# A change to a kernel

A Trainium2 kernel in raw Bass. Each change is traced through the code before it is run; then its result is given, and at the end why.

## The inputs

From the reference program:

~~~python
kernel_name = 'mk_vit_tower_postln_d1_tok_img1024_r4_1ee1a2'
~~~

The reference program's inputs, by name, type and shape:

~~~text
x: float32 [64, 3, 96, 96]
L0_tok_W: float32 [256, 768]
L0_tok_b: float32 [256]
L0_tok_cls_token: float32 [1, 1, 256]
L0_tok_pos_enc: float32 [1, 37, 256]
L0_attn_W_in: float32 [1024, 256]
L0_attn_conv_w: float32 [512, 1, 4]
L0_attn_conv_b: float32 [512]
L0_attn_W_x: float32 [33, 512]
L0_attn_W_dt: float32 [512, 1]
L0_attn_b_dt: float32 [512]
L0_attn_A_log: float32 [512, 16]
L0_attn_D_param: float32 [512]
L0_attn_W_out: float32 [256, 512]
L0_ffn_gate_w: float32 [32, 256]
L0_ffn_expert_gate: float32 [32, 128, 256]
L0_ffn_expert_up: float32 [32, 128, 256]
L0_ffn_expert_down: float32 [32, 256, 128]
L0_ffn_shared_gate_w: float32 [128, 256]
L0_ffn_shared_up_w: float32 [128, 256]
L0_ffn_shared_down_w: float32 [256, 128]
~~~

## The kernel

This version passes the check below. Parts that the changes do not touch are left out, as marked.

~~~python
from contextlib import ExitStack
import concourse.bass as bass
from concourse import mybir
F32 = mybir.dt.float32
BF16 = mybir.dt.bfloat16
ALU = mybir.AluOpType
ACT = mybir.ActivationFunctionType
AX = mybir.AxisListType
P = 128
IMAGES, CHANNELS, SIDE, PATCH = 64, 3, 96, 16
GRID = SIDE // PATCH
PATCHES = GRID * GRID
TOKENS = PATCHES + 1
FEATS = CHANNELS * PATCH * PATCH
DM, DI, STATES, TAPS = 256, 512, 16, 4
EXPERTS, TOPK, GROUPS, TOPG, HID = 32, 8, 8, 4, 128
PER_GROUP = EXPERTS // GROUPS
TI = 6
TILES = -(-IMAGES // TI)
N = TI * TOKENS
NP = TI * PATCHES
KF, KM, KI = FEATS // P, DM // P, DI // P
FIRST_IMAGES = IMAGES - (TILES - 1) * TI
PADT = TOKENS + TAPS - 1
ROWS = 2 * STATES
SPLIT = 3 * ROWS
GCOLS = 4 * P
WCOLS = GCOLS + DM
PAIRS = EXPERTS // 2
EARLY = 2
ROUNDS = 4
SETS = 3
SCANS = STATES // ROUNDS
POOL_READ = 1
AHEAD_BC = [(3,), (4,), (5, 6)]
AHEAD_DECAY = [(2, 3), (4,), (5,)]
FIRST, SECOND, LAST_BUT_ONE, LAST = (-1, 1), (-1, 2), (ROUNDS, 0), (ROUNDS, 1)
def pair_no(p, k):
    return EARLY + SETS * p + k
def is_first(p, k):
    return isinstance(p, int) and (p, k) == FIRST
def weight_set(p, k):
    return SETS if is_first(p, k) else k
def uses(t, p, k):
    return t if is_first(p, k) else (ROUNDS + 1) * t + p + (1 if k == 2 else 0)
def images(t):
    return FIRST_IMAGES if isinstance(t, int) and t == 0 else TI
def width(t):
    return TOKENS * images(t)
def half(t):
    return width(t) // 2
def chunks(t, buffer, size=TOKENS):
    n = buffer.shape[1] // TI // size
    return buffer[:, 0:n * size * images(t)].rearrange("p (c n) -> p c n", c=n)
EPS = 1e-5
SMALL = 2.0 ** -11
def build(nc, x, w_tok, b_tok, cls_tok, pos, w_in, conv_w, conv_b, w_x, w_dt, b_dt, a_log, d_par, w_out,
          gate_w, experts, shared, out):
    with ExitStack() as ctx:
        def sb(name, shape, dt=F32):
            return ctx.enter_context(nc.sbuf_tensor(name, shape, dt))
        def ps(name):
            return ctx.enter_context(nc.psum_tensor(name, [P, 512], F32))
        def sem(name):
            return ctx.enter_context(nc.semaphore(name))
# ... lines 66 to 102 left out
        du = sb("du", [P, KI * N])
        bc_rows = sb("bc_rows", [SPLIT, N], BF16)
        w_rows = sb("w_rows", [SPLIT, N], BF16)
        rest = sb("rest", [SPLIT, N])
# ... lines 107 to 126 left out
        ex = sb("ex", [N // 2, 2, EXPERTS])
        score = sb("score", [N // 2, 2, EXPERTS])
        gsum = sb("gsum", [N // 2, 2, GROUPS + 8 - TOPG])
        gtop = sb("gtop", [N // 2, 2, 8])
        glist = sb("glist", [N // 2, 2, 8])
        gleft = sb("gleft", [N // 2, 2, GROUPS + 8 - TOPG])
        gmask = sb("gmask", [N // 2, 2, GROUPS])
        masked = sb("masked", [N // 2, 2, EXPERTS])
        etop = sb("etop", [N // 2, 2, 8])
        eleft = sb("eleft", [N // 2, 2, EXPERTS])
        wsel = sb("wsel", [N // 2, 2, EXPERTS])
        wsum = sb("wsum", [N // 2, 2])
        winv = sb("winv", [N // 2, 2])
        w3 = sb("w3", [N // 2, 2, 3, EXPERTS])
        expertw = [sb(f"expertw{k}", [P, 2, WCOLS]) for k in range(SETS + 1)]
        tanh_g = sb("tanh_g", [P, 2 * N])
        act_g = sb("act_g", [P, 2 * N])
        hid = [sb(f"hid{k}", [P, 2 * N]) for k in range(SETS)]
        spread_w = [sb(f"spread_w{k}", [P, 2 * N]) for k in range(SETS)]
        hidw = [sb(f"hidw{k}", [P, 2 * N]) for k in range(SETS)]
        tanh_s = sb("tanh_s", [P, N])
        act_s = sb("act_s", [P, N])
        hid_s = sb("hid_s", [P, N])
        Y = [ps("Y0"), ps("Y1")]
        GU = [ps("GU0"), ps("GU1")]
        BC = [ps("BC0"), ps("BC1")]
        O = ps("O")
        W = ps("W")
        def two(t, bank):
            return bank[:, 0:2 * width(t)].rearrange("p (c n) -> p c n", c=2)
        tokw_in = sem("tokw_in")
        embed_in = sem("embed_in")
        mixer_in = sem("mixer_in")
        later_in = sem("later_in")
        ident_step = sem("ident_step")
        cleared = sem("cleared")
        sel_step = sem("sel_step")
        aexp_done = sem("aexp_done")
        columns_done = sem("columns_done")
        posb_step = sem("posb_step")
        mixer_setup = sem("mixer_setup")
        patches_in = sem("patches_in")
        tok_done = sem("tok_done")
        h0_done = sem("h0_done")
        xz_done = sem("xz_done")
        xpad_done = sem("xpad_done")
        tap_done = sem("tap_done")
        conv_done = sem("conv_done")
        conv_tanh = sem("conv_tanh")
        z_tanh = sem("z_tanh")
        x2_done = sem("x2_done")
        z2_done = sem("z2_done")
        dt_done = sem("dt_done")
        rows_done = sem("rows_done")
        bc_split = sem("bc_split")
        w_split = sem("w_split")
        soft_step = sem("soft_step")
# ... lines 184 to 200 left out
        def norm_sems(of):
            return {n: sem(f"{of}_{n}") for n in ("sum", "mean", "centred", "squared", "var", "eps", "rough", "newton", "gate", "done")}
# ... lines 203 to 224 left out
        EMBED_LOADS = [(posb, pos), (tokb, b_tok), (clsb, cls_tok)]
        MIXER_LOADS = [(inw, w_in), (convw, conv_w), (convb, conv_b), (alog, a_log), (xw_raw, w_x), (dpar, d_par),
                       (dt_scale, w_dt), (dt_bias, b_dt)]
        LATER_LOADS = [(sharedw, shared), (outw, w_out), (gatew, gate_w)]
        CLEARED, SEL_STEPS = 3 + SCANS, 4
        CONV_OPS = KI * (TAPS - 1)
        SPLITS = 4
        ROUTE = 19
# ... lines 233 to 245 left out
        def pair_index(t, p, k):
            return PAIRS * t + pair_no(p, k)
        def set_credit(t, p, k):
            return pair_index(t, p, k) + (SETS if is_first(p, k) else 1)
        def normalise(eng, ops, no, sems, to):
            eng.wait_ge(sems["rough"], 2 * no + 2)
            ops.tensor_tensor(chunks(no, newton)[:, 0, :], var_eps[:, 0:width(no)], rough[:, 0:width(no)], ALU.mult).then_inc(sems["newton"], 1)
            eng.wait_ge(sems["newton"], 4 * no + 1)
            ops.tensor_tensor(chunks(no, newton)[:, 1, :], chunks(no, newton)[:, 0, :], rough[:, 0:width(no)], ALU.mult).then_inc(sems["newton"], 1)
            eng.wait_ge(sems["newton"], 4 * no + 2)
            eng.sem_inc(sems["gate"], 1)
            ops.tensor_scalar(chunks(no, newton)[:, 0, :], chunks(no, newton)[:, 1, :], -0.5, 1.5, ALU.mult, ALU.add).then_inc(sems["newton"], 1)
            eng.wait_ge(sems["newton"], 4 * no + 3)
            ops.tensor_tensor(rstd[:, 0:width(no)], chunks(no, newton)[:, 0, :], rough[:, 0:width(no)], ALU.mult).then_inc(sems["newton"], 1)
            eng.wait_ge(sems["newton"], 4 * no + 4)
            ops.tensor_tensor(chunks(no, to), chunks(no, centred), rstd[:, None, 0:width(no)].broadcast_to([P, KM, width(no)]),
                              ALU.mult).then_inc(sems["done"], 1)
        def dve_reads(i, p, k):
            return (SCANS - 1) * (ROUNDS * i + p) + k + (1 if k < POOL_READ else 0)
# ... lines 265 to 273 left out
            def load_weights(t, p, k):
                if not is_first(p, k):
                    early = isinstance(p, int) and (p < 0 or (p == 0 and k < 2))
                    sp.wait_ge(hidw_free, set_credit(t, p, k) - (1 if early else 0))
                elif not isinstance(t, int) or t > 0:
                    sp.wait_ge(hidw_free, PAIRS * (t - 1) + 1 + SETS)
                n = weight_set(p, k)
                sp.dma_start(expertw[n][:], experts[pair_no(p, k)]).then_inc(expertw_in[n], 16)
            def load_patches(t):
                sp.wait_ge(tok_done, t)
                sp.dma_start(chunks(t, patches, PATCHES), x[t]).then_inc(patches_in, 16)
            def send(t):
                sp.wait_ge(out_norm["done"], t + 1)
                sp.dma_start(out[t][:, :, 0:width(t)], chunks(t, outb)).then_inc(out_sent, 16)
# ... lines 288 to 312 left out
        def _(pool):
# ... lines 314 to 329 left out
            def weight(t, p, k):
                g = pair_index(t, p, k)
                pool.wait_ge(gu_free, 2 * g + 4)
                pool.wait_ge(wb_free, g + 2)
                pool.wait_ge(hidw_free, set_credit(t, p, k))
                nc.gpsimd.tensor_tensor(chunks(t, hidw[k]), chunks(t, hid[k]), chunks(t, spread_w[k]), ALU.mult).then_inc(weighted, 1)
            def reads(i, p, k):
                pool.wait_ge(decay_free, STATES * i + SCANS * p + k + 1 + SCANS)
                pool.wait_ge(bc_copied, STATES * i + SCANS * p + k + 3)
                nc.gpsimd.tensor_tensor(
                    chunks(i, read[k]), chunks(i, state[k]),
                    spread_bc[k][:, None, width(i):2 * width(i)].broadcast_to([P, KI, width(i)]),
                    ALU.mult).then_inc(pool_read, 1)
            def add_up(i, p, k):
                if k == POOL_READ:
                    pool.wait_ge(pool_read, ROUNDS * i + p + 1)
                else:
                    pool.wait_ge(read_done, dve_reads(i, p, k))
                pool.wait_ge(y_added, STATES * i + SCANS * p + k + SCANS)
                if k == 0:
                    pool.wait_ge(y_init, i + 1)
                nc.gpsimd.tensor_tensor(chunks(i, y), chunks(i, y), chunks(i, read[k]), ALU.add).then_inc(y_added, 1)
            def scans(i, mixer, experts):
                with pool.Fori(0, ROUNDS) as p:
                    for k in range(SETS):
                        if mixer:
                            if k == POOL_READ:
                                reads(i, p, k)
                            add_up(i, p, k)
                        if experts:
                            weight(i - 1, p, k)
                    if mixer:
                        add_up(i, p, SCANS - 1)
            def turn(i, end, old, nxt):
                t, n = i - 1, i + 1
                if old:
                    weight(t, *LAST_BUT_ONE)
                    weight(t, *LAST)
                if nxt:
                    pool.wait_ge(series_done, n + 1)
                    nc.gpsimd.tensor_tensor(chunks(n, small), chunks(n, small), chunks(n, series), ALU.mult).then_inc(product_done, 1)
                if end:
                    weight(i, *FIRST)
                    weight(i, *SECOND)
                if old:
                    pool.wait_ge(out_sent, 16 * (t + 1))
                    normalise(pool, nc.gpsimd, t, out_norm, outb)
            periods(pool, scans, turn)
        @block.tensor
        def _(pe):
            pe.sem_inc(hidw_free, SETS)
            pe.wait_ge(tokw_in, 16)
            def project_patches(i, m):
                pe.wait_ge(patches_in, 16 * (i + 1))
                for k in range(KF):
                    mm = nc.tensor.matmul(BC[0][:, m * PATCHES * images(i):(m + 1) * PATCHES * images(i)], tokw[:, k, m * P:(m + 1) * P],
                                          chunks(i, patches, PATCHES)[:, k, :], start=(k == 0), stop=(k == KF - 1))
                if m == KM - 1:
                    mm.then_inc(tok_done, 1)
            X_BANKS, Z_BANKS = (Y[1], BC[1]), (BC[0], Y[0])
            def project_in(i, first_chunk, banks):
                for c in range(KI):
                    for k in range(KM):
                        at = first_chunk + c
                        mm = nc.tensor.matmul(banks[c // 2][:, (c % 2) * width(i):(c % 2 + 1) * width(i)], inw[:, k, at * P:(at + 1) * P],
                                              chunks(i, h0)[:, k, :], start=(k == 0), stop=(k == KM - 1))
                    if c % 2:
                        mm.then_inc(xz_done, 1)
            def project_x(i):
                pe.wait_ge(x2_done, 2 * i + 2)
                pe.wait_ge(z2_done, 2 * i + 2)
                for c in range(KI):
                    mm = nc.tensor.matmul(BC[0][:, 0:width(i)], dtw[:, c, :], chunks(i, x2)[:, c, :], start=(c == 0), stop=(c == KI - 1))
                mm.then_inc(dt_done, 1)
                for c in range(KI):
                    mm = nc.tensor.matmul(BC[1][0:SPLIT, 0:width(i)], xw[:, c].rearrange("p a b -> p (a b)"), chunks(i, x2)[:, c, :],
                                          start=(c == 0), stop=(c == KI - 1))
                mm.then_inc(rows_done, 1)
            def products(t, bank, at, w, tokens):
                for k in range(KM):
                    mm = nc.tensor.matmul(bank[:, at:at + width(t)], w[:, k * P:(k + 1) * P], chunks(t, tokens)[:, k, :],
                                          start=(k == 0), stop=(k == KM - 1))
                return mm
            def shared_gate_up(t):
                for g in range(2):
                    mm = products(t, GU[g], 0, sharedw[:, 2 * g * P:], h1)
                mm.then_inc(shared_gu, 1)
            def shared_out(t):
                pe.wait_ge(shared_step, 2 * t + 2)
                for m in range(KM):
                    mm = nc.tensor.matmul(O[:, m * width(t):(m + 1) * width(t)], sharedw[:, (4 + m) * P:(5 + m) * P], hid_s[:, 0:width(t)],
                                          start=(m == 0), stop=False, skip_group_check=True)
            def spread(i, p, k):
                s, q = SCANS * p + k, k % 2
                pe.wait_ge(bc_copied, STATES * i + s + 1)
                for j in range(2):
                    mm = nc.tensor.matmul(BC[q][:, j * width(i):(j + 1) * width(i)], sel[:, STATES * j + s, :],
                                          bc_rows[:, 0:width(i)], start=True, stop=True)
                mm.then_inc(bc_done, 1)
            def gate_up(t, p, k):
                n = weight_set(p, k)
                pe.wait_ge(expertw_in[n], 16 * (uses(t, p, k) + 1))
                for j in range(2):
                    pe.wait_ge(gu_free, 2 * pair_index(t, p, k) + j + 1)
                    for g in range(2):
                        mm = products(t, GU[j], g * width(t), expertw[n][:, j, 2 * g * P:],
                                      h1 if isinstance(p, int) and p < 0 else h1_kept)
                    mm.then_inc(gu_done, 1)
            def spread_weights(t, p, k):
                pe.wait_ge(wb_free, pair_index(t, p, k) + 1)
                for j in range(2):
                    mm = nc.tensor.matmul(W[:, j * width(t):(j + 1) * width(t)], sel[:, 2 * pair_no(p, k) + j, :], w_rows[:, 0:width(t)],
                                          start=True, stop=True)
                mm.then_inc(wb_done, 1)
            def down(t, p, k):
                pe.wait_ge(weighted, pair_index(t, p, k) + SETS + 1)
                for j in range(2):
                    for c in range(KM):
                        mm = nc.tensor.matmul(O[:, c * width(t):(c + 1) * width(t)], expertw[weight_set(p, k)][:, j, GCOLS + c * P:GCOLS + (c + 1) * P],
                                              chunks(t, hidw[k])[:, j, :], start=False, stop=False, skip_group_check=True)
                mm.then_inc(hidw_free, 1)
            def mean(no, sems, source, bank):
                pe.wait_ge(sems["sum"], no + 1)
                for k in range(KM):
                    mm = nc.tensor.matmul(bank[:, 0:width(no)], averager[:], chunks(no, source)[:, k, :], start=(k == 0), stop=(k == KM - 1))
                mm.then_inc(sems["mean"], 1)
            def variance(no, sems, bank):
                pe.wait_ge(sems["squared"], no + 1)
                for k in range(KM):
                    mm = nc.tensor.matmul(bank[:, 0:width(no)], averager[:], chunks(no, squared)[:, k, :], start=(k == 0), stop=(k == KM - 1))
                mm.then_inc(sems["var"], 1)
            def project_out(i):
                pe.wait_ge(gated_done, 2 * i + 2)
                for m in range(KM):
                    for c in range(KI):
                        mm = nc.tensor.matmul(Y[0][:, m * width(i):(m + 1) * width(i)], outw[:, c, m * P:(m + 1) * P],
                                              chunks(i, gated)[:, c, :], start=(c == 0), stop=(c == KI - 1))
                mm.then_inc(outproj_done, 1)
            def logits(i):
                pe.wait_ge(mix_norm["done"], i + 1)
                for b in range(2):
                    for k in range(KM):
                        mm = nc.tensor.matmul(W[0:half(i), b * EXPERTS:(b + 1) * EXPERTS], chunks(i, h1)[:, k, b * half(i):(b + 1) * half(i)],
                                              gatew[:, k, :], start=(k == 0), stop=(k == KM - 1))
                mm.then_inc(logits_done, 1)
            def turn_weights(i):
                pe.wait_ge(route_step, ROUTE * (i + 1))
                for b in range(2):
                    mm = nc.tensor.transpose(W[0:SPLIT, b * half(i):(b + 1) * half(i)],
                                             w3[0:half(i), b].rearrange("p a e -> p (a e)"), ident[0:half(i), 0:half(i)])
                mm.then_inc(w3_turned, 1)
            def scans(i, mixer, experts):
                t = i - 1
                def one_round(p, first, final):
                    for k in range(SETS):
                        if experts:
                            gate_up(t, p, k)
                            if first and k == 0:
                                down(t, *FIRST)
                            spread_weights(t, p, k)
                        for ahead in AHEAD_BC[k]:
                            if mixer and not (final and ahead >= SCANS):
                                spread(i, p, ahead)
                        if experts:
                            down(t, *((p, k - 1) if k else SECOND if first else (p - 1, 2)))
# ... lines 495 to 500 left out
            def turn(i, end, old, nxt):
                t, n = i - 1, i + 1
                if old:
                    gate_up(t, *LAST_BUT_ONE)
                    spread_weights(t, *LAST_BUT_ONE)
                    down(t, ROUNDS - 1, 2)
                if end:
                    pe.wait_ge(bc_copied, STATES * (i + 1) + 2)
                if nxt:
                    project_patches(n, 0)
                if end:
                    project_out(i)
                if old:
                    down(t, *LAST_BUT_ONE)
                if end:
                    if old:
                        pe.wait_ge(wb_free, pair_index(t, *LAST_BUT_ONE) + 2)
                    mean(i, mix_norm, r1, W)
                if nxt:
                    project_patches(n, 1)
                if end:
                    variance(i, mix_norm, W)
                if old:
                    gate_up(t, *LAST)
                    if end:
                        pe.wait_ge(mix_norm["eps"], i + 1)
                    spread_weights(t, *LAST)
                if nxt:
                    if not end:
                        pe.wait_ge(mixer_in, 16 * len(MIXER_LOADS))
                    pe.wait_ge(h0_done, n + 1)
                    project_in(n, 0, X_BANKS)
                if end:
                    if old:
                        pe.wait_ge(wb_free, pair_index(t, *LAST) + 2)
                    logits(i)
                if old:
                    down(t, *LAST)
                if nxt:
                    project_in(n, KI, Z_BANKS)
                if old:
                    mean(t, out_norm, r2, O)
                if end:
                    shared_gate_up(i)
                if nxt:
                    if not end:
                        pe.wait_ge(mixer_setup, 1)
                        pe.wait_ge(sel_step, SEL_STEPS)
                    project_x(n)
                if old:
                    variance(t, out_norm, O)
                if end:
                    pe.wait_ge(shared_step, 2 * i + 2)
                    gate_up(i, *FIRST)
                    turn_weights(i)
                    if old:
                        pe.wait_ge(out_norm["eps"], t + 1)
                    shared_out(i)
                    gate_up(i, *SECOND)
                    pe.wait_ge(w_split, SPLITS * (i + 1))
                    spread_weights(i, *FIRST)
                if nxt:
                    pe.wait_ge(bc_split, SPLITS * (n + 1))
                    pe.wait_ge(soft_step, 3 * n + 1)
                    for k in range(SCANS - 1):
                        spread(n, 0, k)
                    if not end:
                        pe.wait_ge(later_in, 16 * len(LATER_LOADS))
                if end:
                    spread_weights(i, *SECOND)
            periods(pe, scans, turn)
        @block.scalar
        def _(act):
            act.wait_ge(mixer_in, 16 * len(MIXER_LOADS))
            nc.scalar.activation(aexp[:], alog[:], ACT.Exp).then_inc(aexp_done, 1)
            act.wait_ge(columns_done, 1)
            nc.scalar.activation(ln_small[:], small_col[:], ACT.Ln, bias=one_col[:]).then_inc(aexp_done, 1)
            act.wait_ge(cleared, CLEARED)
            act.sem_inc(bc_copied, 2)
            X_BANKS, Z_BANKS = (Y[1], BC[1]), (BC[0], Y[0])
            def read_x(i):
                for b in range(2):
                    act.wait_ge(xz_done, 4 * i + b + 1)
                    for c in range(2 * b, 2 * b + 2):
                        src = X_BANKS[b][:, (c % 2) * width(i):(c % 2 + 1) * width(i)]
                        nc.scalar.activation(xpad[:, c, 0:images(i), TAPS - 1:PADT], src.rearrange("p (a t) -> p a t", a=images(i)),
                                             ACT.Copy).then_inc(xpad_done, 1)
                        nc.scalar.activation(chunks(i, conv)[:, c, :], src, ACT.Identity, scale=convw[:, c, TAPS - 1:TAPS],
                                             bias=convb[:, c:c + 1]).then_inc(tap_done, 1)
            def tanh_z(i):
                for b in range(2):
                    act.wait_ge(xz_done, 4 * i + 3 + b)
                    nc.scalar.activation(chunks(i, half_tanh_z)[:, 2 * b:2 * b + 2, :], two(i, Z_BANKS[b]), ACT.Tanh,
                                         scale=0.5).then_inc(z_tanh, 1)
            def tanh_conv(i):
                for b in range(2):
                    act.wait_ge(conv_done, CONV_OPS * i + CONV_OPS // 2 * (b + 1))
                    nc.scalar.activation(chunks(i, half_tanh)[:, 2 * b:2 * b + 2, :], chunks(i, conv)[:, 2 * b:2 * b + 2, :], ACT.Tanh,
                                         scale=0.5).then_inc(conv_tanh, 1)
            def softplus_exp(i):
                act.wait_ge(dt_done, i + 1)
                for c in range(KI):
                    nc.scalar.activation(chunks(i, soft)[:, c, :], BC[0][:, 0:width(i)], ACT.Abs, scale=dt_scale[:, c:c + 1],
                                         bias=dt_bias[:, c:c + 1])
                    last = nc.scalar.activation(chunks(i, delta)[:, c, :], BC[0][:, 0:width(i)], ACT.Relu, scale=dt_scale[:, c:c + 1],
                                                bias=dt_bias[:, c:c + 1])
                last.then_inc(soft_step, 1)
                act.wait_ge(soft_step, 3 * i + 1)
                nc.scalar.activation(chunks(i, soft), chunks(i, soft), ACT.Exp, scale=-1.0).then_inc(soft_step, 1)
            def softplus_ln(i):
                act.wait_ge(small_done, i + 1)
                nc.scalar.activation(chunks(i, series), chunks(i, small), ACT.Identity, scale=-0.5, bias=one_col[:]).then_inc(series_done, 1)
                nc.scalar.activation(chunks(i, soft), chunks(i, soft), ACT.Ln, bias=one_col[:]).then_inc(soft_step, 1)
            def decays(i, p, k):
                s, k = SCANS * p + k, k % SCANS
                act.wait_ge(decay_free, STATES * i + s + 1)
                for c in range(KI):
                    last = nc.scalar.activation(
                        decay[k][:, c * width(i):(c + 1) * width(i)].rearrange("p (a t) -> p a t", t=TOKENS)[:, :, 1:TOKENS],
                        chunks(i, delta)[:, c, :].rearrange("p (a t) -> p a t", a=images(i))[:, :, 1:TOKENS],
                        ACT.Exp, scale=aneg[:, s, c:c + 1])
                last.then_inc(decay_done, 1)
            def copy_bc(i, p, k):
                s, q, k = SCANS * p + k, k % 2, k % SCANS
                act.wait_ge(bc_done, STATES * i + s + 1)
                act.wait_ge(y_added, STATES * i + s + 1)
                nc.scalar.activation(chunks(i, spread_bc[k]), two(i, BC[q]), ACT.Copy).then_inc(bc_copied, 1)
            def start_y(i):
                act.wait_ge(mixer_setup, 1)
                act.wait_ge(x2_done, 2 * i + 2)
                for c in range(KI):
                    last = nc.scalar.activation(chunks(i, y)[:, c, :], chunks(i, x2)[:, c, :], ACT.Copy,
                                                scale=half_d[:, c:c + 1])
                last.then_inc(y_init, 1)
            def gate_tanh(t, p, k):
                for j in range(2):
                    act.wait_ge(gu_done, 2 * pair_index(t, p, k) + j + 1)
                    nc.scalar.activation(chunks(t, tanh_g)[:, j, :], GU[j][:, 0:width(t)], ACT.Tanh, scale=0.5).then_inc(tanh_done, 1)
            def copy_weights(t, p, k):
                act.wait_ge(wb_done, pair_index(t, p, k) + 1)
                act.wait_ge(weighted, set_credit(t, p, k))
                nc.scalar.activation(chunks(t, spread_w[k]), two(t, W), ACT.Copy).then_inc(wb_free, 1)
            def pair(t, p, k):
                gate_tanh(t, p, k)
                copy_weights(t, p, k)
            def square(no, sems):
                act.wait_ge(sems["centred"], no + 1)
                nc.scalar.activation(chunks(no, squared), chunks(no, centred), ACT.Square).then_inc(sems["squared"], 1)
            def read_variance(no, sems, bank):
                act.wait_ge(sems["var"], no + 1)
                nc.scalar.activation(var_eps[:, 0:width(no)], bank[:, 0:width(no)], ACT.Identity, bias=eps_col[:]).then_inc(sems["eps"], 1)
            def rough_rstd(no, sems):
                act.wait_ge(sems["eps"], no + 1)
                nc.scalar.activation(rough[:, 0:width(no)], var_eps[:, 0:width(no)], ACT.Ln).then_inc(sems["rough"], 1)
                act.wait_ge(sems["rough"], 2 * no + 1)
                nc.scalar.activation(rough[:, 0:width(no)], rough[:, 0:width(no)], ACT.Exp, scale=-0.5).then_inc(sems["rough"], 1)
            def scans(i, mixer, experts):
                def one_round(p, final):
                    for k in range(SETS):
                        if experts:
                            pair(i - 1, p, k)
                        for ahead in AHEAD_DECAY[k]:
                            if mixer and not (final and ahead >= SCANS):
                                decays(i, p, ahead)
                        for ahead in AHEAD_BC[k]:
                            if mixer and not (final and ahead >= SCANS):
                                copy_bc(i, p, ahead)
                with act.Fori(0, ROUNDS - 1) as p:
                    one_round(p, False)
                one_round(ROUNDS - 1, True)
            def turn(i, end, old, nxt):
                t, n = i - 1, i + 1
                if old:
                    pair(t, *LAST_BUT_ONE)
                if end:
                    square(i, mix_norm)
                    nc.scalar.preload_act_table_set("natural_log_exp_and_others")
                    read_variance(i, mix_norm, W)
                    rough_rstd(i, mix_norm)
                if old:
                    pair(t, *LAST)
                if nxt:
                    read_x(n)
                if end:
                    act.wait_ge(logits_done, i + 1)
                    nc.scalar.activation(ex[0:half(i)], W[0:half(i), 0:2 * EXPERTS].rearrange("p (b e) -> p b e", b=2), ACT.Exp,
                                         scale=-1.0).then_inc(ex_done, 1)
                if nxt:
                    tanh_z(n)
                    tanh_conv(n)
                if end:
                    act.wait_ge(shared_gu, i + 1)
                    nc.scalar.activation(tanh_s[:, 0:width(i)], GU[0][:, 0:width(i)], ACT.Tanh, scale=0.5).then_inc(shared_tanh, 1)
                if old:
                    square(t, out_norm)
                if end:
                    nc.scalar.activation(chunks(i, h1_kept), chunks(i, h1), ACT.Copy).then_inc(h1_kept_done, 1)
                if nxt:
                    start_y(n)
                    softplus_exp(n)
                if old:
                    read_variance(t, out_norm, O)
                if end:
                    gate_tanh(i, *FIRST)
                nc.scalar.preload_act_table_set("natural_log_exp_and_others")
                if nxt:
                    softplus_ln(n)
                if old:
                    rough_rstd(t, out_norm)
                if end:
                    gate_tanh(i, *SECOND)
                    copy_weights(i, *FIRST)
                if nxt:
                    for k in range(SCANS - 1):
                        copy_bc(n, 0, k)
                    act.wait_ge(delta_done, n + 1)
                    decays(n, 0, 0)
                    decays(n, 0, 1)
                if end:
                    copy_weights(i, *SECOND)
            periods(act, scans, turn)
        @block.vector
        def _(dve):
# ... lines 724 to 732 left out
            for m in range(KM):
                nc.vector.tensor_scalar(posb[:, m, 0:1], posb[:, m, 0:1], clsb[:, m:m + 1], None, ALU.add)
                last = nc.vector.tensor_scalar(posb[:, m, 1:TOKENS], posb[:, m, 1:TOKENS], tokb[:, m:m + 1], None, ALU.add)
            last.then_inc(posb_step, 1)
            dve.wait_ge(posb_step, 1)
            dve.wait_ge(cleared, CLEARED)
            def set_up_mixer():
                dve.wait_ge(mixer_in, 16 * len(MIXER_LOADS))
                for part in range(3):
                    nc.vector.tensor_scalar(xw[:, :, part, :], xw_raw[:, :, 1:1 + ROWS], 0.5, None, ALU.mult)
                nc.vector.tensor_scalar(dtw[:], xw_raw[:, :, 0:1].broadcast_to([P, KI, P]), 0.5, None, ALU.mult)
                dve.wait_ge(aexp_done, 2)
                nc.vector.tensor_scalar(aneg[:].rearrange("p s c -> p c s"), aexp[:].rearrange("p (c s) -> p c s", c=KI),
                                        -1.0, None, ALU.mult)
                nc.vector.tensor_scalar(half_d[:], dpar[:], 0.5, None, ALU.mult).then_inc(mixer_setup, 1)
            def split(no, step, bank, rows):
                base = SPLITS * no
                nc.vector.tensor_copy(rows[:, 0:width(no)], bank[0:SPLIT, 0:width(no)]).then_inc(step, 1)
                dve.wait_ge(step, base + 1)
                nc.vector.tensor_tensor(rest[:, 0:width(no)], bank[0:SPLIT, 0:width(no)], rows[:, 0:width(no)], ALU.subtract).then_inc(step, 1)
                dve.wait_ge(step, base + 2)
                nc.vector.tensor_copy(mid[:, 0:width(no)], rest[:, 0:width(no)]).then_inc(step, 1)
                dve.wait_ge(step, base + 3)
                nc.vector.tensor_copy(rows[ROWS:2 * ROWS, 0:width(no)], mid[ROWS:2 * ROWS, 0:width(no)])
                nc.vector.tensor_tensor(rows[2 * ROWS:SPLIT, 0:width(no)], rest[2 * ROWS:SPLIT, 0:width(no)], mid[2 * ROWS:SPLIT, 0:width(no)],
                                        ALU.subtract).then_inc(step, 1)
            def tokens(i):
                dve.wait_ge(tok_done, i + 1)
                for m in range(KM):
                    h0m = chunks(i, h0)[:, m, :].rearrange("p (a t) -> p a t", a=images(i))
                    nc.vector.tensor_tensor(
                        h0m[:, :, 1:TOKENS], BC[0][:, m * PATCHES * images(i):(m + 1) * PATCHES * images(i)].rearrange("p (a t) -> p a t", a=images(i)),
                        posb[:, m:m + 1, 1:TOKENS].broadcast_to([P, images(i), PATCHES]), ALU.add)
                    last = nc.vector.tensor_copy(h0m[:, :, 0:1], posb[:, m:m + 1, 0:1].broadcast_to([P, images(i), 1]))
                last.then_inc(h0_done, 1)
            def convolve(i, b):
                for k in range(TAPS - 1):
                    for c in range(2 * b, 2 * b + 2):
                        if k == 0:
                            dve.wait_ge(xpad_done, KI * i + c + 1)
                            dve.wait_ge(tap_done, KI * i + c + 1)
                        else:
                            dve.wait_ge(conv_done, CONV_OPS * i + CONV_OPS // 2 * b + 2 * (k - 1) + c % 2 + 1)
                        convc = chunks(i, conv)[:, c, :].rearrange("p (a t) -> p a t", a=images(i))
                        nc.vector.scalar_tensor_tensor(convc, xpad[:, c, 0:images(i), k:k + TOKENS], convw[:, c, k:k + 1],
                                                       convc, ALU.mult, ALU.add).then_inc(conv_done, 1)
            def silu_z(i):
                for b in range(2):
                    dve.wait_ge(z_tanh, 2 * i + b + 1)
                    nc.vector.scalar_tensor_tensor(chunks(i, z2)[:, 2 * b:2 * b + 2, :], chunks(i, half_tanh_z)[:, 2 * b:2 * b + 2, :], 1.0,
                                                   two(i, (BC[0], Y[0])[b]), ALU.add, ALU.mult).then_inc(z2_done, 1)
            def silu_conv(i):
                for b in range(2):
                    dve.wait_ge(conv_tanh, 2 * i + b + 1)
                    nc.vector.scalar_tensor_tensor(chunks(i, x2)[:, 2 * b:2 * b + 2, :], chunks(i, half_tanh)[:, 2 * b:2 * b + 2, :], 1.0,
                                                   chunks(i, conv)[:, 2 * b:2 * b + 2, :], ALU.add, ALU.mult).then_inc(x2_done, 1)
            def softplus_small(i):
                dve.wait_ge(soft_step, 3 * i + 2)
                nc.vector.tensor_scalar(chunks(i, small), chunks(i, soft), SMALL, None, ALU.min).then_inc(small_done, 1)
            def softplus_sum(i):
                dve.wait_ge(soft_step, 3 * i + 3)
                nc.vector.scalar_tensor_tensor(chunks(i, soft), chunks(i, soft), ln_small[:], chunks(i, delta), ALU.max,
                                               ALU.add).then_inc(softplus_step, 1)
                dve.wait_ge(softplus_step, i + 1)
                dve.wait_ge(product_done, i + 1)
                nc.vector.scalar_tensor_tensor(chunks(i, delta), chunks(i, soft), ln_small[:], chunks(i, small), ALU.subtract,
                                               ALU.add).then_inc(delta_done, 1)
            def delta_x(i):
                dve.wait_ge(delta_done, i + 1)
                nc.vector.scalar_tensor_tensor(chunks(i, du), chunks(i, x2), 0.5, chunks(i, delta), ALU.mult, ALU.mult).then_inc(du_done, 1)
                dve.wait_ge(du_done, i + 1)
            def shared_expert(t):
                dve.wait_ge(shared_tanh, t + 1)
                nc.vector.scalar_tensor_tensor(act_s[:, 0:width(t)], tanh_s[:, 0:width(t)], 1.0, GU[0][:, 0:width(t)], ALU.add,
                                               ALU.mult).then_inc(shared_step, 1)
                dve.wait_ge(shared_step, 2 * t + 1)
                nc.vector.scalar_tensor_tensor(hid_s[:, 0:width(t)], act_s[:, 0:width(t)], 0.5, GU[1][:, 0:width(t)], ALU.mult,
                                               ALU.mult).then_inc(shared_step, 1)
            def drives(i, p, k):
                s, q, k = SCANS * p + k, k % 2, k % SCANS
                dve.wait_ge(bc_copied, STATES * i + s + 3)
                nc.vector.tensor_tensor(chunks(i, drive[q]), chunks(i, du),
                                        spread_bc[k][:, None, 0:width(i)].broadcast_to([P, KI, width(i)]),
                                        ALU.mult).then_inc(drive_done, 1)
            def scan(i, p, k):
                s, q, k = SCANS * p + k, k % 2, k % SCANS
                dve.wait_ge(decay_done, STATES * i + s + 1)
                dve.wait_ge(drive_done, STATES * i + s + 1)
                dve.wait_ge(y_added, STATES * i + s + 1)
                nc.vector.tensor_tensor_scan(state[k][:, 0:KI * width(i)], decay[k][:, 0:KI * width(i)],
                                             drive[q][:, 0:KI * width(i)], 0.0, ALU.mult, ALU.add).then_inc(decay_free, 1)
            def reads(i, p, k):
                dve.wait_ge(decay_free, STATES * i + SCANS * p + k + 1 + SCANS)
                nc.vector.tensor_tensor(
                    chunks(i, read[k]), chunks(i, state[k]),
                    spread_bc[k][:, None, width(i):2 * width(i)].broadcast_to([P, KI, width(i)]),
                    ALU.mult).then_inc(read_done, 1)
            def act_gate(t, p, k, j):
                dve.wait_ge(tanh_done, 2 * pair_index(t, p, k) + j + 1)
                nc.vector.scalar_tensor_tensor(chunks(t, act_g)[:, j, :], chunks(t, tanh_g)[:, j, :], 1.0, GU[j][:, 0:width(t)], ALU.add,
                                               ALU.mult).then_inc(act_done, 1)
            def times_up(t, p, k, j):
                dve.wait_ge(act_done, 2 * pair_index(t, p, k) + j + 1)
                if j == 0:
                    dve.wait_ge(weighted, set_credit(t, p, k))
                nc.vector.tensor_tensor(chunks(t, hid[k])[:, j, :], chunks(t, act_g)[:, j, :], GU[j][:, width(t):2 * width(t)], ALU.mult).then_inc(gu_free, 1)
            def hidden(t, p, k):
                for j in range(2):
                    act_gate(t, p, k, j)
                    times_up(t, p, k, j)
            def centre(no, sems, source, bank):
                dve.wait_ge(sems["mean"], no + 1)
                nc.vector.tensor_tensor(chunks(no, centred), chunks(no, source), bank[:, None, 0:width(no)].broadcast_to([P, KM, width(no)]),
                                        ALU.subtract).then_inc(sems["centred"], 1)
            def router(i):
                done = [0]
                def in_turn(ins):
                    done[0] += 1
                    ins.then_inc(route_step, 1)
                    dve.wait_ge(route_step, ROUTE * i + done[0])
                def gate():
                    dve.sem_inc(route_gate, 1)
                dve.wait_ge(ex_done, i + 1)
                in_turn(nc.vector.tensor_scalar(ex[0:half(i)], ex[0:half(i)], 1.0, None, ALU.add))
                in_turn(nc.vector.reciprocal(score[0:half(i)], ex[0:half(i)]))
                in_turn(nc.vector.tensor_reduce(gsum[0:half(i), :, 0:GROUPS],
                                                score[0:half(i)].rearrange("p b (g e) -> p b g e", g=GROUPS), AX.X, ALU.add))
                for b in range(2):
                    gate()
                    in_turn(nc.vector.max(gtop[0:half(i), b, :], gsum[0:half(i), b, :]))
                in_turn(nc.vector.tensor_copy(glist[0:half(i), :, 0:TOPG], gtop[0:half(i), :, 0:TOPG]))
                for b in range(2):
                    gate()
                    in_turn(nc.vector.match_replace(gleft[0:half(i), b, :], glist[0:half(i), b, :], gsum[0:half(i), b, :], -1.0))
                in_turn(nc.vector.tensor_scalar(gmask[0:half(i)], gleft[0:half(i), :, 0:GROUPS], -1.0, None, ALU.is_equal))
                in_turn(nc.vector.tensor_tensor(
                    masked[0:half(i)].rearrange("p b (g e) -> p b g e", g=GROUPS), score[0:half(i)].rearrange("p b (g e) -> p b g e", g=GROUPS),
                    gmask[0:half(i), :, :, None].broadcast_to([half(i), 2, GROUPS, PER_GROUP]), ALU.mult))
                for b in range(2):
                    gate()
                    in_turn(nc.vector.max(etop[0:half(i), b, :], masked[0:half(i), b, :]))
                for b in range(2):
                    gate()
                    in_turn(nc.vector.match_replace(eleft[0:half(i), b, :], etop[0:half(i), b, :], masked[0:half(i), b, :], -1.0))
                in_turn(nc.vector.scalar_tensor_tensor(wsel[0:half(i)], eleft[0:half(i)], -1.0, masked[0:half(i)], ALU.is_equal, ALU.mult))
                in_turn(nc.vector.tensor_reduce(wsum[0:half(i)], wsel[0:half(i)], AX.X, ALU.add))
                in_turn(nc.vector.tensor_scalar(wsum[0:half(i)], wsum[0:half(i)], 1e-12, None, ALU.max))
                in_turn(nc.vector.reciprocal(winv[0:half(i)], wsum[0:half(i)]))
                for b in range(2):
                    last = nc.vector.tensor_scalar(w3[0:half(i), b], wsel[0:half(i), b:b + 1, :].broadcast_to([half(i), 3, EXPERTS]),
                                                   winv[0:half(i), b:b + 1], 0.5, ALU.mult, ALU.mult)
                last.then_inc(route_step, 1)
                assert done[0] + 1 == ROUTE, done
            def scans(i, mixer, experts):
                t = i - 1
                def one_round(p, final):
                    for k in range(SETS):
                        if experts:
                            act_gate(t, p, k, 0)
                        if mixer:
                            if k == 1:
                                scan(i, p, 2)
                            else:
                                reads(i, p, (0, None, 3)[k])
                        if experts:
                            times_up(t, p, k, 0)
                            act_gate(t, p, k, 1)
                        if mixer and not (final and k == 2):
                            drives(i, p, (1, 3, 4)[k])
                        if experts:
                            times_up(t, p, k, 1)
                        if mixer:
                            if k == 0:
                                scan(i, p, 1)
                                drives(i, p, 2)
                            elif k == 1:
                                reads(i, p, 2)
                                scan(i, p, 3)
                            elif not final:
                                scan(i, p, 4)
                with dve.Fori(0, ROUNDS - 1) as p:
                    one_round(p, False)
                one_round(ROUNDS - 1, True)
            def turn(i, end, old, nxt):
                t, n = i - 1, i + 1
                if old:
                    hidden(t, *LAST_BUT_ONE)
                if end:
                    dve.wait_ge(y_added, STATES * (i + 1) + SCANS)
                    for b in range(2):
                        nc.vector.scalar_tensor_tensor(chunks(i, gated)[:, 2 * b:2 * b + 2, :], chunks(i, y)[:, 2 * b:2 * b + 2, :],
                                                       0.5, chunks(i, z2)[:, 2 * b:2 * b + 2, :], ALU.mult,
                                                       ALU.mult).then_inc(gated_done, 1)
                    dve.wait_ge(outproj_done, i + 1)
                    nc.vector.tensor_tensor(chunks(i, r1), two(i, Y[0]), chunks(i, h0), ALU.add).then_inc(mix_norm["sum"], 1)
                    centre(i, mix_norm, r1, W)
                if nxt:
                    tokens(n)
                    if not end:
                        set_up_mixer()
                if end:
                    normalise(dve, nc.vector, i, mix_norm, h1)
                if old:
                    hidden(t, *LAST)
                if nxt:
                    convolve(n, 0)
                if old:
                    dve.wait_ge(hidw_free, PAIRS * (t + 1) + SETS)
                    dve.wait_ge(h1_kept_done, t + 1)
                    nc.vector.tensor_tensor(chunks(t, r2), two(t, O), chunks(t, h1_kept), ALU.add).then_inc(out_norm["sum"], 1)
                if nxt:
                    convolve(n, 1)
                    silu_z(n)
                    silu_conv(n)
                if old:
                    dve.wait_ge(out_norm["sum"], t + 1)
                    centre(t, out_norm, r2, O)
                if end:
                    shared_expert(i)
                    router(i)
                if nxt:
                    softplus_small(n)
                if end:
                    hidden(i, *FIRST)
                    dve.wait_ge(w3_turned, i + 1)
                    split(i, w_split, W, w_rows)
                if nxt:
                    dve.wait_ge(rows_done, n + 1)
                    split(n, bc_split, BC[1], bc_rows)
                    softplus_sum(n)
                if end:
                    hidden(i, *SECOND)
                if nxt:
                    delta_x(n)
                    drives(n, 0, 0)
                    scan(n, 0, 0)
            periods(dve, scans, turn)
def kernel(**inputs):
    import numpy as _np
    import concourse.bacc as _bacc
    from concourse import mybir as _mybir
    from concourse.bass_utils import run_bass_kernel_spmd as _run
    a = {k: _np.asarray(v) for k, v in inputs.items()}
    def rows(w):
        w = w.reshape(w.shape[0] // P, P, *w.shape[1:])
        return w.transpose(1, 0, *range(2, w.ndim))
    x = _np.zeros((TILES * TI, CHANNELS, GRID, PATCH, GRID, PATCH), a["x"].dtype)
    rows_of = _np.r_[0:FIRST_IMAGES, TI:TILES * TI]
    x[rows_of] = a["x"].reshape(IMAGES, CHANNELS, GRID, PATCH, GRID, PATCH)
    x = x.reshape(TILES, TI, CHANNELS, GRID, PATCH, GRID, PATCH).transpose(0, 2, 4, 6, 1, 3, 5)
    x = x.reshape(TILES, KF, P, NP).transpose(0, 2, 1, 3)
    def expert(gate, up, down):
        e = gate.shape[0]
        g, u = (w.transpose(0, 2, 1).reshape(e, KM, P, HID).transpose(0, 2, 1, 3).reshape(e, P, KM * HID)
                for w in (gate, up))
        return _np.concatenate([g, u, down.transpose(0, 2, 1)], axis=2)
    experts = expert(a["L0_ffn_expert_gate"], a["L0_ffn_expert_up"], a["L0_ffn_expert_down"])
# ... lines 990 to 1011 left out
    for name, v in given.items():
        v = _np.ascontiguousarray(v)
        arrays[f"in_{name}_dram"] = v
        args.append(nc.dram_tensor(f"in_{name}_dram", v.shape, _mybir.dt.from_np(v.dtype), kind="ExternalInput").ap())
    args.append(nc.dram_tensor("out_dram", (TILES, P, KM, N), _mybir.dt.float32, kind="ExternalOutput").ap())
# ... lines 1017 to 1021 left out
~~~

## The check

Each version is built for the chip and then run in the instruction-level simulator with its race detector on. The run must end, and the outputs must be finite and agree with the reference within bounds. A version can fail by a data race, a semaphore race, a deadlock, NaN or inf, wrong values, a read of memory that it has not written, or a refusal by the build. The simulator fills memory that was never written with NaN and refuses most reads of bytes that still belong to an earlier tile. The race detector takes semaphore waits and drains, with what follows from them, as order. Queue order serves between TensorE's matmuls and transposes, except in the row-tile case below; on another engine it does not order a compute instruction's write after an earlier compute instruction's read, whatever the distance. It also counts as data races, when nothing orders them, two engines on one PSUM bank and 32-partition quadrant, reads included; two matmuls from different row tiles of one tiling mode into one bank and quadrant; and two Pool instructions in which different Q7 cores both read or both write the same 16 partitions, the cores being counted from each operand's start partition. A wait on an engine's compute instruction covers its earlier compute instructions. Most reads of SBUF or PSUM bytes last written under another tensor's name are refused, padding included.

## Change 1, to the kernel above

~~~diff
--- before.py
+++ after.py
@@ -152,6 +152,7 @@
         BC = [ps("BC0"), ps("BC1")]
         O = ps("O")
         W = ps("W")
+        X_BANKS, Z_BANKS = (Y[1], BC[1]), (Y[0], Y[1])
         def two(t, bank):
             return bank[:, 0:2 * width(t)].rearrange("p (c n) -> p c n", c=2)
         tokw_in = sem("tokw_in")
@@ -386,7 +387,6 @@
                                           chunks(i, patches, PATCHES)[:, k, :], start=(k == 0), stop=(k == KF - 1))
                 if m == KM - 1:
                     mm.then_inc(tok_done, 1)
-            X_BANKS, Z_BANKS = (Y[1], BC[1]), (BC[0], Y[0])
             def project_in(i, first_chunk, banks):
                 for c in range(KI):
                     for k in range(KM):
@@ -397,7 +397,6 @@
                         mm.then_inc(xz_done, 1)
             def project_x(i):
                 pe.wait_ge(x2_done, 2 * i + 2)
-                pe.wait_ge(z2_done, 2 * i + 2)
                 for c in range(KI):
                     mm = nc.tensor.matmul(BC[0][:, 0:width(i)], dtw[:, c, :], chunks(i, x2)[:, c, :], start=(c == 0), stop=(c == KI - 1))
                 mm.then_inc(dt_done, 1)
@@ -536,8 +535,6 @@
                     logits(i)
                 if old:
                     down(t, *LAST)
-                if nxt:
-                    project_in(n, KI, Z_BANKS)
                 if old:
                     mean(t, out_norm, r2, O)
                 if end:
@@ -556,6 +553,9 @@
                     if old:
                         pe.wait_ge(out_norm["eps"], t + 1)
                     shared_out(i)
+                if nxt:
+                    project_in(n, KI, Z_BANKS)
+                if end:
                     gate_up(i, *SECOND)
                     pe.wait_ge(w_split, SPLITS * (i + 1))
                     spread_weights(i, *FIRST)
@@ -577,7 +577,6 @@
             nc.scalar.activation(ln_small[:], small_col[:], ACT.Ln, bias=one_col[:]).then_inc(aexp_done, 1)
             act.wait_ge(cleared, CLEARED)
             act.sem_inc(bc_copied, 2)
-            X_BANKS, Z_BANKS = (Y[1], BC[1]), (BC[0], Y[0])
             def read_x(i):
                 for b in range(2):
                     act.wait_ge(xz_done, 4 * i + b + 1)
@@ -667,6 +666,8 @@
                                 copy_bc(i, p, ahead)
                 with act.Fori(0, ROUNDS - 1) as p:
                     one_round(p, False)
+                if mixer:
+                    tanh_z(i)
                 one_round(ROUNDS - 1, True)
             def turn(i, end, old, nxt):
                 t, n = i - 1, i + 1
@@ -686,7 +687,6 @@
                     nc.scalar.activation(ex[0:half(i)], W[0:half(i), 0:2 * EXPERTS].rearrange("p (b e) -> p b e", b=2), ACT.Exp,
                                          scale=-1.0).then_inc(ex_done, 1)
                 if nxt:
-                    tanh_z(n)
                     tanh_conv(n)
                 if end:
                     act.wait_ge(shared_gu, i + 1)
@@ -780,7 +780,7 @@
                 for b in range(2):
                     dve.wait_ge(z_tanh, 2 * i + b + 1)
                     nc.vector.scalar_tensor_tensor(chunks(i, z2)[:, 2 * b:2 * b + 2, :], chunks(i, half_tanh_z)[:, 2 * b:2 * b + 2, :], 1.0,
-                                                   two(i, (BC[0], Y[0])[b]), ALU.add, ALU.mult).then_inc(z2_done, 1)
+                                                   two(i, Z_BANKS[b]), ALU.add, ALU.mult).then_inc(z2_done, 1)
             def silu_conv(i):
                 for b in range(2):
                     dve.wait_ge(conv_tanh, 2 * i + b + 1)
@@ -915,9 +915,12 @@
                 one_round(ROUNDS - 1, True)
             def turn(i, end, old, nxt):
                 t, n = i - 1, i + 1
+                if end:
+                    silu_z(i)
                 if old:
                     hidden(t, *LAST_BUT_ONE)
                 if end:
+                    dve.wait_ge(z2_done, 2 * i + 2)
                     dve.wait_ge(y_added, STATES * (i + 1) + SCANS)
                     for b in range(2):
                         nc.vector.scalar_tensor_tensor(chunks(i, gated)[:, 2 * b:2 * b + 2, :], chunks(i, y)[:, 2 * b:2 * b + 2, :],
@@ -942,7 +945,6 @@
                     nc.vector.tensor_tensor(chunks(t, r2), two(t, O), chunks(t, h1_kept), ALU.add).then_inc(out_norm["sum"], 1)
                 if nxt:
                     convolve(n, 1)
-                    silu_z(n)
                     silu_conv(n)
                 if old:
                     dve.wait_ge(out_norm["sum"], t + 1)
@@ -951,14 +953,14 @@
                     shared_expert(i)
                     router(i)
                 if nxt:
+                    dve.wait_ge(rows_done, n + 1)
+                    split(n, bc_split, BC[1], bc_rows)
                     softplus_small(n)
                 if end:
                     hidden(i, *FIRST)
                     dve.wait_ge(w3_turned, i + 1)
                     split(i, w_split, W, w_rows)
                 if nxt:
-                    dve.wait_ge(rows_done, n + 1)
-                    split(n, bc_split, BC[1], bc_rows)
                     softplus_sum(n)
                 if end:
                     hidden(i, *SECOND)
~~~

### Trace

1. The diff in order.
   - Shared scope: `X_BANKS` = (Y[1], BC[1]) as before; `Z_BANKS` goes from (BC[0], Y[0]) to (Y[0], Y[1]). The two local definitions (PE, ACT) go.
   - PE `project_x`: the `z2_done` wait goes (BC[0], BC[1]).
   - PE `turn`: `project_in(n, KI, Z_BANKS)` moves from after `down(t, *LAST)` to after `shared_out(i)` (Y[0], Y[1], `xz_done`).
   - ACT: `tanh_z` leaves `turn` and runs as `tanh_z(i)` before the last round of `scans` (`half_tanh_z`, `z_tanh`).
   - DVE: `silu_z` reads `Z_BANKS[b]`, leaves the nxt branch and becomes `silu_z(i)` at the head of `turn` when `end`; a wait on `z2_done` 2i+2 is added before `gated`.
   - DVE: the bc split moves before `softplus_small` and the w split (`rest`, `mid`, `bc_rows`, BC[1]).

2. Names and sizes. `Y` and `BC` are created just above the new line, so all three closures can read it. The widest z half is two(i, bank) = 2*222 = 444 fp32, below 512, so each half fits its bank. `silu_z` has one SBUF tensor and one PSUM tensor as inputs and writes SBUF. The Trainium skill's PSUM page forbids two tensor inputs from PSUM for VectorE; there is only one here. No tensor is added.

3. Does the z product overwrite x in Y[1] before ACT has read it? In turn(i), `project_in(n, 0, X_BANKS)` fills Y[1] with x chunks 0 and 1, and ACT `read_x(n)` reads each chunk twice. The z product now comes after `project_x(n)` on PE. That begins with `pe.wait_ge(x2_done, 2 * i + 2)` for n. x2 is written after `conv_tanh`, an ACT instruction later than all of `read_x(n)`. A wait covers the earlier instructions of that engine, so both banks of x have been read. At the old position no such wait would have stood in front. The new position supplies it.

4. Is Y[0] free at the z product? `project_out(i)` writes it and DVE reads it into `r1`, incrementing mix_norm["sum"]. PE `mean(i, mix_norm, r1, W)` waits for sum i+1 earlier in the same turn. In the opening turn with only nxt, nothing has used Y[0]. This closes both cases.

5. Does anything touch Y[0] or Y[1] while z stays there through the scans? In the printed code PE writes GU, W, O and BC in the rounds; ACT reads GU, W and BC; DVE reads GU. `Y` appears only in `project_out`, the `r1` add and the X/Z sets. Lines 495 to 500 are left out.

6. Reuse in the next turn. PE `project_out(i)` waits `gated_done` 2i+2. DVE issues `gated` only after `dve.wait_ge(z2_done, 2 * i + 2)`, and each `silu_z` waits for its `z_tanh`. So both the ACT and DVE reads of Y[0] and Y[1] end before `project_out(i)` writes Y[0], and before `project_in(n, 0, X_BANKS)` writes Y[1] later in the queue. Between ACT and DVE, DVE reads Y[0] after z_tanh 2i+1, when ACT may be reading Y[1]: different banks. Y[1] waits for 2i+2.

7. `xz_done` counts. X adds 2 and Z adds 2 per tile. Tile 0: X gives 1, 2, Z gives 3, 4. `read_x(0)` waits 1, 2; `tanh_z(0)` waits 3, 4. Tile 5: X 21, 22, Z 23, 24, with tanh waits 4*5+3 = 23 and 24. Tile 10: Z 43, 44. X(n+1) comes after `gated_done`, hence after `tanh_z(n)`, so the counter does not run ahead. `z_tanh` gives 2 per tile, 21 and 22 for tile 10, as DVE expects.

8. BC[0] without the `z2_done` wait. Its last content before `project_x(n)` is the patch product, read by DVE `tokens(n)`. PE has waited `h0_done` n+1. For BC[1], `x2_done` covers `read_x`. z2 no longer involves either bank, so the removed wait protected nothing still there. Nor does its removal drop an older DVE order: `silu_conv` came after `silu_z`.

9. SBUF hazards of the late z.
   - `half_tanh_z`: ACT writes for tile i after `xz_done` of i, which follows PE's wait for `gated_done` of i-1, hence `silu_z(i-1)`. Ordered.
   - `z2`: `silu_z(i)` overwrites what `gated(i-1)` read. DVE waited `outproj_done` i in the previous turn, and PE had waited both gated increments. Ordered; then the new own-engine wait orders the read of z2.
   - `h0`: the late z product reads h0(n); `tokens(n+1)` overwrites it after tok_done n+2, a later matmul on PE. Ordered.
   - Could `half_tanh_z` be another name for a scan buffer? Its definition lies in the omitted lines; it stays open and is not taken as a fault.

10. The moved split. `bc_rows` was read by the spreads of the old scans; DVE waits `rows_done` n+1, a later matmul than those reads, before the copy. `rest` and `mid` are now used by bc first, then w. The bc split's final subtraction reads them, and the w split overwrites `rest` only after `dve.wait_ge(step, base + 1)`, which rests on a DVE copy later than that subtraction and so covers it. `mid` is written after base+2. The next turn's bc split has the same shape against the w split. PE spreads into BC[1] only after `bc_split` SPLITS*(n+1), and into BC[0] after `soft_step` 3n+1. Both readers are finished.

11. Can the new order lock up? DVE after `router(i)` waits `rows_done`. PE reaches `project_x(n)` after `shared_gate_up(i)`, needing x2_done, already issued by DVE before the router. `softplus_small` needs soft_step 3n+2 from ACT `softplus_exp`, which needs dt_done and soft_step 3n+1. ACT then needs out_norm["var"], and PE `variance(t)` needs only ACT's `square`. PE `gate_up(i, *FIRST)` needs shared_step 2i+2, from DVE before the router. `turn_weights` needs the router. PE issues Z without a wait, then SECOND waits for DVE's FIRST, which is free to run. ACT `softplus_ln` needs `small_done`, issued before DVE's FIRST. No cycle.

12. The late tanh. ACT waits in scans(i) for increments PE made in the turn before, and DVE needs `z_tanh` only after its own last round, so ACT's last round can proceed. For the last tile, turn(10) with `end` still calls `silu_z(10)`. `periods` is left out; mixer and end are presumed paired on the same i, as PE, DVE and Pool already require for `y_added`. Tanh already alternates with Exp in the rounds through `gate_tanh`; the ScalarE page places the table load before any activation that needs one.

13. Values. Z chunks 0,1 go to Y[0] and 2,3 to Y[1] through banks[c // 2]; ACT and DVE take b = 0, 1 in the same order. The arithmetic is unchanged.

14. Weighing. The riskiest new access is the z product into Y[1], which held x; `pe.wait_ge(x2_done, 2 * i + 2)` in `project_x` closes it. The residual doubt lies in omitted buffer definitions. The forecast is that the version passes.

Verdict before the run: it passes the check (chance of passing: 88 in 100).

### Result

The version passed the check.

## Why change 1 passed

A near version deadlocked:

~~~text
DeadlockException: Deadlock detected!
simulate(): machine quiescent with 14 timeline(s) still parked — deadlock:
  Core 0: DVE waits for an instruction of its own.
  The program has branches, so an instruction said to be still to come may never run.
  Core 0: DVE is stuck at I-4949 (TensorScalarPtr, kernel.py:802): delta_done (Sem131) is 0 and must be >= 1. DVE I-5178 (TensorScalarPtr, kernel.py:798) would add 1, but comes 126 instructions after this wait, on the same engine; 3 more instructions would add to it.
[cut]
~~~

From that version to this one:

~~~diff
--- before.py
+++ after.py
@@ -961,4 +961,5 @@
                     dve.wait_ge(w3_turned, i + 1)
                     split(i, w_split, W, w_rows)
+                if nxt:
                     softplus_sum(n)
                 if end:
~~~

The easiest place to break is the guard left when `split(n, bc_split, BC[1], bc_rows)` moves up out of the `nxt` block. `softplus_sum(n)` stays behind, directly after `split(i, w_split, W, w_rows)` under `if end:`. It must also run in the opening turn, where `nxt` holds and `end` does not. The printed `if nxt:` before it secures that.

Without that line, the near version's opening turn skips `softplus_sum(0)` but still runs `delta_x(0)`, whose `dve.wait_ge(delta_done, i + 1)` asks for 1. The only `delta_done` increment is inside `softplus_sum`. The message says exactly this: `delta_done` is 0 and must be >= 1, and I-5178, the next adder, comes 126 instructions later on the same DVE. An in-order queue parked on its own later instruction never moves. The deciding rule, that an increment must not sit behind its own wait, follows from the code and the message.

The late z product is also covered: it follows `project_x(n)`, whose `pe.wait_ge(x2_done, 2 * i + 2)` puts `read_x(n)` before Y[1] is overwritten. PE's wait on `gated_done` 2i+2 in `project_out(i)` covers the earlier `silu_z(i)` reads of Y[0] on DVE; `dve.wait_ge(z2_done, 2 * i + 2)` before `gated` orders its read of `z2` after the writes by `silu_z(i)`.

On a chip. No chip run of this version is shown, and a pass in the simulator leaves that open.

The trace in hindsight. The forecast was right. Steps 3, 4, 6 and 8 decide the bank questions and step 10 the shared `rest` and `mid`; their numbers recount correctly. Step 11 finds no cycle in a turn with both `end` and `nxt`, but never runs the opening turn, where the near version hangs, so the `softplus_sum` guard was not tested. Step 12 is false in "as PE, DVE and Pool already require for `y_added`": no printed PE line waits on `y_added`; PE waits on `bc_copied`, while ACT, DVE and Pool wait on `y_added`. Steps 5, 9 and 12 lean on left-out lines (495 to 500, the definition of `half_tanh_z`, `periods`). The pass settles those doubts for the simulator only.

To carry over. When a block is moved out of one guarded branch, check under which condition each statement left behind now runs, and trace the opening turn to see that every increment is still issued before the same engine's wait for it.
